# A change to a kernel

A Trainium2 kernel in raw Bass. Each change is traced through the code before it is run; then its result is given, and at the end why.

## The inputs

From the reference program:

~~~python
kernel_name = 'mk_gnn_resnorm_d1_gnn_r32_a27dbc'
_drawn_inputs = setup_inputs
def setup_inputs(seed: int=0):
    np.random.seed(seed)
    _w = jnp.asarray
    def _rec_inputs():
        import jax
        import jax.numpy as jnp
        _gk = jax.random.key(seed)
        x = -0.000202 + 1 * jax.random.normal(jax.random.fold_in(_gk, 1), (25000, 256), jnp.float32)
        src = jax.random.randint(jax.random.fold_in(_gk, 2), (12500,), 0, 25000, jnp.int32)
        dst = jax.random.randint(jax.random.fold_in(_gk, 3), (12500,), 0, 25000, jnp.int32)
        _o = jnp.argsort(dst, stable=True)
        src = src[_o]
        dst = dst[_o]
        edge_attr_256 = -5.16925e-05 + 1.00005 * jax.random.normal(jax.random.fold_in(_gk, 11), (12500, 256), jnp.float32)
        return (x, src, dst, edge_attr_256)
    x, src, dst, edge_attr_256 = _rec_inputs()
    def _L0_gnn_setup():
        import jax, jax.numpy as jnp
        import numpy as np
        N, E, F = (25000, 12500, 256)
        EPS = 1e-05
        def _bn(h, gamma, beta):
            mu = jnp.mean(h, axis=0)
            var = jnp.var(h, axis=0)
            return (h - mu) * jax.lax.rsqrt(var + EPS) * gamma + beta
        key = jax.random.key(seed)
        ks = jax.random.split(key, 8)
        def w(k, shape):
            return jax.random.normal(k, shape, jnp.float32) * 0.05
        return {'x': jax.random.normal(ks[0], (N, F), jnp.float32), 'edge_index': jax.random.randint(ks[1], (2, E), 0, N, dtype=jnp.int32), 'edge_attr': jax.random.normal(ks[2], (E, F), jnp.float32), 'w_full1': w(ks[3], (F, 3 * F)), 'b_full1': jnp.zeros((F,), jnp.float32), 'w_full2': w(ks[4], (F, F)), 'b_full2': jnp.zeros((F,), jnp.float32), 'w_n1': w(ks[5], (F, 3 * F)), 'b_n1': jnp.zeros((F,), jnp.float32), 'w_n2': w(ks[6], (F, F)), 'b_n2': jnp.zeros((F,), jnp.float32), 'gamma_int': jnp.ones((F,), jnp.float32), 'beta_int': jnp.zeros((F,), jnp.float32), 'gamma_bn': jnp.ones((F,), jnp.float32), 'beta_bn': jnp.zeros((F,), jnp.float32)}
    _L0_gnn_all = _L0_gnn_setup()
    _L0_gnn_in = {k: v for k, v in _L0_gnn_all.items() if k in ('w_full1', 'b_full1', 'w_full2', 'b_full2', 'w_n1', 'b_n1', 'w_n2', 'b_n2', 'gamma_int', 'beta_int', 'gamma_bn', 'beta_bn')}
    del _L0_gnn_all
    return {'x': x, 'src': src, 'dst': dst, 'edge_attr_256': edge_attr_256, 'L0_gnn_w_full1': _L0_gnn_in['w_full1'], 'L0_gnn_b_full1': _L0_gnn_in['b_full1'], 'L0_gnn_w_full2': _L0_gnn_in['w_full2'], 'L0_gnn_b_full2': _L0_gnn_in['b_full2'], 'L0_gnn_w_n1': _L0_gnn_in['w_n1'], 'L0_gnn_b_n1': _L0_gnn_in['b_n1'], 'L0_gnn_w_n2': _L0_gnn_in['w_n2'], 'L0_gnn_b_n2': _L0_gnn_in['b_n2'], 'L0_gnn_gamma_int': _L0_gnn_in['gamma_int'], 'L0_gnn_beta_int': _L0_gnn_in['beta_int'], 'L0_gnn_gamma_bn': _L0_gnn_in['gamma_bn'], 'L0_gnn_beta_bn': _L0_gnn_in['beta_bn']}
def setup_inputs(seed=0):
    import zlib
    import numpy as np
    out = dict(_drawn_inputs(seed))
    spreads = {'L0_gnn_b_full1': (0.0, 0.8),
     'L0_gnn_b_full2': (0.0, 0.8),
     'L0_gnn_b_n1': (0.0, 0.295),
     'L0_gnn_b_n2': (0.0, 0.1),
     'L0_gnn_gamma_int': (1.0, 0.6),
     'L0_gnn_beta_int': (0.0, 0.8),
     'L0_gnn_gamma_bn': (1.0, 0.2),
     'L0_gnn_beta_bn': (0.0, 0.1)}
    factors = {}
    for name, (base, spread) in spreads.items():
        noise = np.random.default_rng([zlib.crc32(name.encode()), seed]).standard_normal(out[name].shape)
        drawn = base * np.exp(spread * noise) if base else spread * noise
        out[name] = jnp.asarray(drawn.astype(out[name].dtype))
    for name, factor in factors.items():
        out[name] = (out[name] * factor).astype(out[name].dtype)
    return out
~~~

## The kernel

This version passes the check below. Parts that the changes do not touch are left out, as marked.

~~~python
from contextlib import ExitStack
import concourse.bass as bass
from concourse import mybir
F32 = mybir.dt.float32
F32R = mybir.dt.float32r
I32 = mybir.dt.int32
ALU = mybir.AluOpType
ACT = mybir.ActivationFunctionType
P = 128
EPS = 1e-5
def in_order(eng, body, pieces, ring):
    for first, count in pieces:
        looped = count // ring * ring if count >= 2 * ring else 0
        if looped:
            with eng.Fori(0, looped // ring) as i:
                for u in range(ring):
                    s = first + u
                    body(i * ring + s, s % ring, i + s // ring)
        for s in range(first + looped, first + count):
            body(s, s % ring, s // ring)
def gnn_program(nc, x, src, dst, edge_attr, w_full1, b_full1, w_full2, b_full2,
                w_n1, b_n1, w_n2, b_n2, gamma_int, beta_int, gamma_bn, beta_bn, out):
    N, F = x.shape
# ... lines 24 to 26 left out
    TG = 4
    GE = TG * P
    G = E // GE
# ... lines 30 to 34 left out
    TR = (N + DUMP + 1023) // 1024 * 1024
    ZR = TR // (G + 1) // P
    assert ZR * P * (G + 1) == TR
    RJ = 5
    NJ = N // P
    C = NJ // RJ
    assert C * RJ == NJ
    NTAIL = N - NJ * P
    NMAIN = NJ * P
    RES = 24
    HM = MC * GE + TG * F
    hm_dram = nc.dram_tensor("hm_dram", (G + 1, P, HM), F32, kind="Internal").ap()
    table = nc.dram_tensor("node_table", (TR, F), F32, kind="Internal").ap()
# ... lines 48 to 53 left out
    def sem(name):
        return ctx.enter_context(nc.semaphore(name))
    def rows_of(g):
        return [P] * TG if not (isinstance(g, int) and g == G) else TAIL
    with ctx:
        def keep(name, shape, dt=F32):
            return ctx.enter_context(nc.sbuf_tensor(name, shape, dt))
        bank = ctx.enter_context(nc.psum_tensor("bank", [P, 8, 512], F32))
        ident = keep("ident", [P, P])
        ones = keep("ones", [P, P])
# ... lines 64 to 69 stand in the diff
        passed = {n: sem("passed_" + n) for n in ("sp", "act", "dve", "pool")}
        def pass_waits(eng, n):
            eng.sem_inc(passed[n], 1)
        def bn_coefficients(dve, mean, var, gamma, beta, scale, shift, step, var_done, std_done):
            n = [0]
            def link(ins):
                n[0] += 1
                ins.then_inc(step, 1)
                dve.wait_ge(step, n[0])
            dve.tensor_scalar(var, var, 0.0, EPS, ALU.max, ALU.add).then_inc(var_done, 1)
            dve.wait_ge(std_done, 1)
            link(dve.reciprocal(var, var))
            link(dve.tensor_tensor(scale, var, gamma, ALU.mult))
            link(dve.tensor_tensor(mean, mean, scale, ALU.mult))
            link(dve.tensor_tensor(shift, beta, mean, ALU.subtract))
        def bn_std(act, var, var_done, std_done):
            act.wait_ge(var_done, 1)
            act.activation(var, var, ACT.Sqrt).then_inc(std_done, 1)
        with ExitStack() as s1:
            def sb(name, shape, dt=F32):
                return s1.enter_context(nc.sbuf_tensor(name, shape, dt))
# ... lines 91 to 106 left out
            before = sb("before", [P, GE])
# ... lines 108 to 116 left out
            c_ident, c_ones, c_mask = sem("c_ident"), sem("c_ones"), sem("c_mask")
            c_zero, c_idx = sem("c_zero"), sem("c_idx")
            idx_in, w_in, vec_in = sem("idx_in"), sem("w_in"), sem("vec_in")
            idx_float, idx_turned, idx_ready = sem("idx_float"), sem("idx_turned"), sem("idx_ready")
            w_turned, w_hi, w_lo = sem("w_turned"), sem("w_hi"), sem("w_lo")
            cur_ready = sem("cur_ready")
            land_x = [sem("land_x0"), sem("land_x1")]
            land_e = [sem("land_e0"), sem("land_e1")]
            drow_in = [sem("drow_in0"), sem("drow_in1")]
            turned, hi_ready, lo_ready = sem("turned"), sem("hi_ready"), sem("lo_ready")
# ... lines 127 to 144 left out
            def _(sp):
# ... lines 146 to 151 left out
                def load_rows(g, slot):
                    rows = rows_of(g)
# ... lines 154 to 169 left out
                for to, v in ((b2c, b2[H]), (gamma_c, gamma_int), (beta_c, beta_int)):
                    sp.dma_start(to[:, :], v.rearrange("(c m) -> m c", m=P), allow_slow_non_contiguous=True).then_inc(vec_in, 16)
                for to, v in ((b2b, b2[M]), (gamma_row, gamma_bn), (beta_row, beta_bn)):
                    sp.dma_start(to[:, :], v.rearrange("(o f) -> o f", o=1).to_broadcast([P, F])).then_inc(vec_in, 16)
                load_rows(1, 1)
                sp.wait_ge(c_zero, 1)
                def store(g, slot):
                    sp.wait_ge(taken[H], g * 2 + 2)
                    pass_waits(sp, "sp")
                    sp.wait_ge(taken[M], g * 2 + 2)
                    pass_waits(sp, "sp")
                    sp.dma_start(hm_dram[bass.ds(g, 1), :, :].rearrange("o p n -> (o p) n"),
                                 hm[:, slot, :]).then_inc(stored[slot], 16)
                def body(g, slot, turn):
                    sp.dma_start(table[bass.ds(g * (P * ZR), P * ZR), :].rearrange("(p j) f -> p j f", p=P),
                                 zero[:, :].unsqueeze(1).to_broadcast([P, ZR, F])).then_inc(zeroed, 16)
                    if not (isinstance(g, int) and g == 0):
                        store(g - 1, 1 - slot)
                    if not (isinstance(g, int) and g + 2 > G):
                        sp.wait_ge(turned, KC * g + KC)
                        pass_waits(sp, "sp")
                        sp.wait_ge(counted, g + 1)
                        pass_waits(sp, "sp")
                        load_rows(g + 2, slot)
# ... lines 194 to 205 left out
            def _(pool):
                pool.memset(idx_raw[:, :, :], 0).then_inc(c_idx, 1)
                pool.memset(ident[:, :], 0.0).then_inc(c_ident, 1)
                pool.wait_ge(c_ident, 1)
                pool.affine_select(out=ident[:, :], in_=ident[:, :], compare_op=ALU.not_equal, fill=1.0, base=0,
# ... lines 211 to 216 stand in the diff
                    pool.wait_ge(cur_ready, g + 1)
                    pass_waits(pool, "pool")
                    for kind in range(2):
                        for t, r in enumerate(rows_of(g)):
                            pool.indirect_dma_start(
# ... lines 222 to 231 left out
                pool.iota(lane[:, :, :], pattern=[[0, G + 1], [P, TG]], base=N, channel_multiplier=1).then_inc(lane_made, 1)
                def body(g, slot, turn):
                    if not (isinstance(g, int) and g + 2 > G):
                        pool.wait_ge(turned, KC * g + KC)
                        gather(g + 2, slot)
                in_order(pool, body, [(0, 1), (1, G - 4), (G - 3, 2)], 2)
            @block.scalar
            def _(act):
                for u, (layer, b, k) in enumerate(units):
                    act.wait_ge(w_turned, u + 1)
                    to = (w1hl if layer == 1 else w2hl)[0][:, b, k, :]
                    act.activation(to, bank[:, TURN + u % 2, 0:F], ACT.Copy).then_inc(w_hi, 1)
                act.wait_ge(vec_in, 16 * 8)
                def round_chunk(g, k):
# ... lines 246 to 249 left out
                    act.activation(xT[0][:, k, 0:n], bank[:, TURN + k % 2, 0:n], ACT.Copy).then_inc(hi_ready, 1)
# ... lines 251 to 270 left out
                def body(g, slot, turn):
                    silu(g, H)
                    if not (isinstance(g, int) and g == G):
                        for k in range(KC):
                            round_chunk(g + 1, k)
                    silu(g, M)
                    take_h(g, slot, turn)
# ... lines 278 to 282 left out
            def _(dve):
# ... lines 284 to 312 left out
                def take_m(g, slot):
                    rows = rows_of(g)
# ... lines 315 to 335 left out
                def count_earlier(g, slot, turn):
                    rows = rows_of(g)
# ... lines 338 to 349 left out
                def body(g, slot, turn):
                    split(g, H)
                    if not (isinstance(g, int) and g == 0):
                        take_m(g - 1, 1 - slot)
                        count_h(g - 1, 1 - slot)
                    if not (isinstance(g, int) and g == G):
                        for k in range(KC):
                            rest_chunk(g + 1, k)
                    split(g, M)
                    count_earlier(g, slot, turn)
# ... lines 360 to 386 left out
            def _(pe):
# ... lines 388 to 400 left out
                def turn_chunk(g, k, slot, turn):
                    rows = rows_of(g)
# ... lines 403 to 409 left out
                    kind, half = divmod(k, F // P)
# ... lines 411 to 441 left out
                def layer2_m(g):
                    rows = rows_of(g)
# ... lines 444 to 456 left out
                def body(g, slot, turn):
                    for k in range(KC):
                        layer1(g, H, k)
                    if not (isinstance(g, int) and g == 0):
                        layer2_m(g - 1)
                    for k in range(KC):
                        layer1(g, M, k)
                        if not (isinstance(g, int) and g == G):
                            turn_chunk(g + 1, k, 1 - slot, turn + slot)
                    layer2_h(g)
# ... lines 467 to 471 left out
        with ExitStack() as s2:
            def sb(name, shape, dt=F32):
                return s2.enter_context(nc.sbuf_tensor(name, shape, dt))
# ... lines 475 to 478 left out
            msg = sb("msg", [P, 2, TG, F])
            msg_hl = [sb("msg_hi", [P, 2, TG, F], F32R), sb("msg_lo", [P, 2, TG, F], F32R)]
# ... lines 481 to 483 left out
            group_in = [sem(f"group_in{i}") for i in range(R2)]
            scored, score_turned, msg_ready = sem("scored"), sem("score_turned"), sem("msg_ready")
            msg_hi_ready, msg_lo_ready, same_ready = sem("msg_hi_ready"), sem("msg_lo_ready"), sem("same_ready")
            combined, sums_ready, added = sem("combined"), sem("sums_ready"), sem("added")
            cur2_ready = sem("cur2_ready")
            same_at = [sum(range(b + 1)) * P for b in range(TG)]
            block = s2.enter_context(nc.Block())
            def is_first(g, n=1):
                return isinstance(g, int) and g < n
            def parts_of(g):
                rows = rows_of(g)
                return [(P, slice(0, TG))] if len(rows) == TG else [(r, slice(t, t + 1)) for t, r in enumerate(rows)]
            def edge_banks(first, par):
                return bank[:, first + 2 * par:first + 2 * par + 2, :].rearrange("p b (t f) -> p (b t) f", t=2)
            @block.sync
            def _(sp):
                def load(g, slot):
                    rows = rows_of(g)
# ... lines 502 to 513 left out
                                     .to_broadcast([P, REST])).then_inc(group_in[slot], 16)
                for g in range(R2):
                    load(g, g)
                def body(g, slot, turn):
                    sp.wait_ge(same_ready, g + 1)
# ... lines 519 to 525 stand in the diff
                    par = slot % 2
                    if not is_first(g, 2):
                        dve.wait_ge(msg_lo_ready, g - 1)
                    dve.wait_ge(score_turned, g + 1)
# ... lines 530 to 536 stand in the diff
                    if not is_first(g, 2):
                        dve.wait_ge(combined, g - 1)
                    for b, r in enumerate(rows):
                        n = min((b + 1) * P, GE if len(rows) == TG else REST)
# ... lines 541 to 543 left out
                def low(g, slot):
                    par = slot % 2
# ... lines 546 to 550 left out
                def body(g, slot, turn):
                    low(g, slot)
                    if not (isinstance(g, int) and g == G):
                        message(g + 1, (slot + 1) % R2, turn + (slot + 1) // R2)
                        compare(g + 1, (slot + 1) % R2)
# ... lines 556 to 559 left out
            def _(act):
                def score_of(g, slot, turn):
                    rows = rows_of(g)
                    n = GE if len(rows) == TG else REST
                    act.wait_ge(group_in[slot], turn * 32 + (32 if len(rows) == TG else 64))
# ... lines 565 to 570 left out
                def high(g, slot):
                    par = slot % 2
                    act.wait_ge(msg_ready, g + 1)
                    if not is_first(g, 2):
                        act.wait_ge(combined, g - 1)
                    for r, ts in parts_of(g):
                        last = act.activation(msg_hl[0][0:r, par, ts, :], msg[0:r, par, ts, :], ACT.Copy)
                    last.then_inc(msg_hi_ready, 1)
                def take_sums(g, slot):
                    par = slot % 2
                    act.wait_ge(combined, g + 1)
                    if not is_first(g, 2):
                        act.wait_ge(added, 64 * g - 64)
                    for r, ts in parts_of(g):
# ... lines 585 to 594 stand in the diff
                high(0, 0)
                in_order(act, body, [(0, 2), (2, G - 4), (G - 2, 3)], R2)
            @block.tensor
            def _(pe):
# ... lines 599 to 609 stand in the diff
                    rows, par = rows_of(g), slot % 2
                    pe.wait_ge(same_ready, g + 1)
                    pe.wait_ge(msg_lo_ready, g + 1)
                    if not is_first(g, 2):
                        pe.wait_ge(sums_ready, g - 1)
                    for a, ra in enumerate(rows):
                        for b in range(a, len(rows)):
                            for v in range(2):
                                last = pe.matmul(edge_banks(0, par)[0:ra, a, :],
# ... lines 619 to 643 stand in the diff
                            in_=sums[0:r, slot, t, :], in_offset=None, compute_op=ALU.add).then_inc(added, 16)
                in_order(pool, body, [(0, 1), (1, G - 2), (G - 1, 2)], 2)
                pool.wait_ge(added, 64 * G + 16 * len(TAIL))
        with ExitStack() as s3:
            def sb(name, shape, dt=F32):
                return s3.enter_context(nc.sbuf_tensor(name, shape, dt))
            R = 3
            RT = 2 * R
            W = RJ * F
# ... lines 653 to 655 left out
            xr = sb("xr", [P, R, W])
            ob = sb("ob", [P, R, W])
            unread = sb("unread", [P, W], mybir.dt.bfloat16)
            tail_t = sb("tail_t", [P, F])
            tail_x = sb("tail_x", [P, F])
            tail_o = sb("tail_o", [P, F])
            row_sum = sb("row_sum", [P, RT, RJ])
            row_sq = sb("row_sq", [P, RT, RJ])
            row_mean = sb("row_mean", [P, RT, RJ])
            row_var = sb("row_var", [P, RT, RJ])
            row_rstd = sb("row_rstd", [P, RT, RJ])
            row_shift = sb("row_shift", [P, RT, RJ])
            table_v = table[0:NMAIN, :].rearrange("(p c j) f -> p c (j f)", p=P, c=C)
# ... lines 669 to 675 stand in the diff
                return v[:, bass.ds(c, 1), :].rearrange("p o n -> p (o n)")
            ahead = (RES - 1 - 3) // RT * RT
            PIECES = [(0, 3), (3, ahead), (3 + ahead, RES - 1 - ahead),
                      (RES + 2, (C - 1 - RES - 2) // RT * RT)]
            PIECES.append((sum(PIECES[-1]), C - sum(PIECES[-1])))
            stays = {}
            def chunks_in_order(eng, body):
                for first, count in PIECES:
                    stays["now"] = first < RES
                    in_order(eng, body, [(first, count)], RT)
            def in_res(c):
                return c < RES if isinstance(c, int) else stays["now"]
            def kept(c, slot, part=slice(0, W)):
                if in_res(c):
                    return res[:, bass.ds(c, 1), part].rearrange("p o n -> p (o n)")
# ... lines 691 to 777 stand in the diff
            tail_ready, tail_stored, tail_step, tail_std = sem("tail_ready"), sem("tail_stored"), sem("tail_step"), sem("tail_std")
# ... lines 779 to 784 stand in the diff
                def body(c, slot, turn):
                    if not is_first(c, R):
                        sp.wait_ge(y_ready, c - R + 1)
                        pass_waits(sp, "sp")
                    sp.dma_start(xr[:, slot % R, :], chunk(x_v, c)).then_inc(x_in[slot % R], 16)
# ... lines 790 to 798 stand in the diff
                sp.wait_ge(tail_ready, 1)
                sp.dma_start(out[NMAIN:N, :], tail_o[0:NTAIL, :]).then_inc(tail_stored, 16)
                sp.wait_ge(tail_stored, 16)
                for i in range(R):
                    sp.wait_ge(out_done[i], 16 * ((C - i + R - 1) // R))
            @block.tensor
            def _(pe):
                sums_pe(pe)
                pe.wait_ge(shift_ready, 1)
# ... lines 808 to 821 stand in the diff
                def scale(c, slot, turn):
                    if not in_res(c):
# ... lines 824 to 873 stand in the diff
                    s[0] += 1
# ... lines 875 to 880 stand in the diff
                link(dve.tensor_tensor(tt, tt, n_shift[0:n, :], ALU.add))
                link(dve.tensor_tensor(tt, tt, tail_x[0:n, :], ALU.add))
                link(dve.scalar_tensor_tensor(out=tt, in0=tt, scalar=0.0, in1=tail_x[0:n, :],
                                              op0=ALU.max, op1=ALU.add, accum_out=total))
                link(dve.scalar_tensor_tensor(out=tail_o[0:n, :], in0=tt, scalar=1.0, in1=tt,
                                              op0=ALU.mult, op1=ALU.mult, accum_out=squares))
                link(dve.tensor_scalar(mean, total, 1.0 / F, None, ALU.mult))
                link(dve.tensor_tensor(var, mean, mean, ALU.mult))
                link(dve.scalar_tensor_tensor(out=var, in0=squares, scalar=1.0 / F, in1=var, op0=ALU.mult, op1=ALU.subtract))
                dve.tensor_scalar(var, var, 0.0, EPS, ALU.max, ALU.add).then_inc(tail_var, 1)
# ... lines 891 to 893 left out
                dve.tensor_scalar(tail_o[0:n, :], tt, rstd, None, ALU.mult).then_inc(tail_ready, 1)
            @block.scalar
            def _(act):
                sums_act(act)
                def squares(c, slot):
                    act.wait_ge(y_ready, c + 1)
                    if not is_first(c, 1):
                        act.wait_ge(y_squared, c)
                    pass_waits(act, "act")
                    for j in range(RJ):
                        last = act.activation(unread[:, row(j)], kept(c, slot, row(j)), ACT.Square,
                                              accum_out=row_sq[:, slot, j:j + 1])
                    last.then_inc(y_squared, 1)
                def root(c, slot):
                    act.wait_ge(var_ready, c + 1)
                    act.activation(row_var[:, slot, :], row_var[:, slot, :], ACT.Sqrt).then_inc(std_ready, 1)
                def norm(c, slot, turn):
                    act.wait_ge(coef, c + 1)
# ... lines 912 to 923 stand in the diff
                    squares(c, slot)
                    if not is_first(c, 3):
                        put(c - 3, (slot + RT - 3) % RT)
                    if not is_first(c, 1):
                        root(c - 1, (slot + RT - 1) % RT)
                    if not is_first(c, 2):
                        norm(c - 2, (slot + RT - 2) % RT, turn - (1 if slot < 2 else 0))
# ... lines 931 to 958 left out
~~~

## The check

Each version is built for the chip and then run in the instruction-level simulator with its race detector on. The run must end, and the outputs must be finite and agree with the reference within bounds. A version can fail by a data race, a semaphore race, a deadlock, NaN or inf, wrong values, a read of memory that it has not written, or a refusal by the build. The simulator fills memory that was never written with NaN and refuses most reads of bytes that still belong to an earlier tile. The race detector takes semaphore waits and drains, with what follows from them, as order. Queue order serves between TensorE's matmuls and transposes, except in the row-tile case below; on another engine it does not order a compute instruction's write after an earlier compute instruction's read, whatever the distance. It also counts as data races, when nothing orders them, two engines on one PSUM bank and 32-partition quadrant, reads included; two matmuls from different row tiles of one tiling mode into one bank and quadrant; and two Pool instructions in which different Q7 cores both read or both write the same 16 partitions, the cores being counted from each operand's start partition. A wait on an engine's compute instruction covers its earlier compute instructions. Most reads of SBUF or PSUM bytes last written under another tensor's name are refused, padding included.

## Change 1, to the kernel above

~~~diff
--- before.py
+++ after.py
@@ -64,6 +64,7 @@
         dst_col = keep("dst_col", [P, (G + 1) * TG])
         scatter_idx = keep("scatter_idx", [P, (G + 1) * TG], I32)
         earlier = keep("earlier", [P, (G + 1) * TG])
+        ones_r = keep("ones_r", [P, P], F32R)
         h_scale, h_shift = keep("h_scale", [P, MC]), keep("h_shift", [P, MC])
         n_scale, n_shift = keep("n_scale", [P, F]), keep("n_shift", [P, F])
         gamma_row, beta_row = keep("gamma_row", [P, F]), keep("beta_row", [P, F])
@@ -211,6 +212,7 @@
                                    pattern=[[-1, P]], channel_multiplier=1).then_inc(c_ident, 1)
                 pool.memset(zero[:, :], 0.0).then_inc(c_zero, 1)
                 pool.memset(ones[:, :], 1.0).then_inc(c_ones, 1)
+                pool.memset(ones_r[:, :].bitcast(F32), 1.0).then_inc(c_ones, 1)
                 def gather(g, slot):
                     n = len(rows_of(g))
                     pool.tensor_copy(cur[:, slot, :, 0:n], idx[:, :, bass.ds(g * TG, n)]).then_inc(cur_ready, 1)
@@ -519,7 +521,7 @@
                     pass_waits(sp, "sp")
                     load(g + R2, slot)
                 in_order(sp, body, [(0, G - R2), (G - R2, 1)], R2)
-            SC = 4
+            SC, CS = 4, 6
             @block.vector
             def _(dve):
                 def message(g, slot, turn):
@@ -530,7 +532,7 @@
                     for r, ts in parts_of(g):
                         k = TG if r == P and ts.stop == TG else 1
                         m = hm2[0:r, slot, MC * GE:HM].rearrange("p (t f) -> p t f", f=F)[:, ts, :]
-                        last = dve.tensor_tensor(msg[0:r, par, ts, :], edge_banks(SC, par)[0:r, ts, :], m, ALU.mult)
+                        last = dve.tensor_tensor(msg[0:r, par, ts, :], edge_banks(SC, 0)[0:r, ts, :], m, ALU.mult)
                     last.then_inc(msg_ready, 1)
                 def compare(g, slot):
                     rows = rows_of(g)
@@ -585,10 +587,10 @@
                         last = act.activation(sums[0:r, par, ts, :], edge_banks(0, par)[0:r, ts, :], ACT.Copy)
                     last.then_inc(sums_ready, 1)
                 def body(g, slot, turn):
+                    if not (isinstance(g, int) and g + 1 > G):
+                        high(g + 1, slot + 1)
                     if not (isinstance(g, int) and g + 2 > G):
                         score_of(g + 2, (slot + 2) % R2, turn + (slot + 2) // R2)
-                    if not (isinstance(g, int) and g + 1 > G):
-                        high(g + 1, slot + 1)
                     take_sums(g, slot)
                 score_of(0, 0, 0)
                 score_of(1, 1, 0)
@@ -599,11 +601,11 @@
                 def turn_scores(g, slot):
                     par = slot % 2
                     pe.wait_ge(scored, g + 1)
-                    if not is_first(g, 2):
-                        pe.wait_ge(msg_ready, g - 1)
+                    if not is_first(g, 1):
+                        pe.wait_ge(msg_ready, g)
                     for c in range(MC):
                         for t, r in enumerate(rows_of(g)):
-                            last = pe.transpose(edge_banks(SC, par)[0:r, t, c * P:(c + 1) * P],
+                            last = pe.transpose(edge_banks(SC, 0)[0:r, t, c * P:(c + 1) * P],
                                                 score[:, par, c, t * P:t * P + r], ident[:, :])
                     last.then_inc(score_turned, 1)
                 def combine(g, slot):
@@ -619,25 +621,30 @@
                                                  same[0:rows[b], par, same_at[b] + a * P:same_at[b] + a * P + ra],
                                                  msg_hl[v][0:rows[b], par, b, :],
                                                  start=(b == a and v == 0), stop=(b == len(rows) - 1 and v == 1))
+                    for b, r in enumerate(rows):
+                        for v in range(2):
+                            last = pe.matmul(bank[:, CS, 0:F], ones_r[0:r, :], msg_hl[v][0:r, par, b, :],
+                                             start=(is_first(g, 1) and b == 0 and v == 0),
+                                             stop=(isinstance(g, int) and g == G and b == len(rows) - 1 and v == 1))
                     last.then_inc(combined, 1)
                 def body(g, slot, turn):
+                    if not (isinstance(g, int) and g + 1 > G):
+                        turn_scores(g + 1, 1 - slot)
                     combine(g, slot)
-                    if not (isinstance(g, int) and g + 2 > G):
-                        turn_scores(g + 2, slot)
                 turn_scores(0, 0)
-                turn_scores(1, 1)
                 in_order(pe, body, [(0, 2), (2, G - 4), (G - 2, 3)], 2)
             @block.gpsimd
             def _(pool):
                 def body(g, slot, turn):
                     rows = rows_of(g)
-                    if not is_first(g, 1):
-                        pool.wait_ge(added, 64 * g)
                     pool.tensor_copy(cur2[:, slot, 0:len(rows)], scatter_idx[:, bass.ds(g * TG, len(rows))]).then_inc(cur2_ready, 1)
                     pool.wait_ge(cur2_ready, g + 1)
                     pass_waits(pool, "pool")
                     pool.wait_ge(sums_ready, g + 1)
                     pass_waits(pool, "pool")
+                    if not is_first(g, 1):
+                        pool.wait_ge(added, 64 * g)
+                        pass_waits(pool, "pool")
                     for t, r in enumerate(rows):
                         pool.indirect_dma_start(
                             out=table, out_offset=bass.IndirectOffsetOnAxis(ap=cur2[0:r, slot, t:t + 1], axis=0),
@@ -669,7 +676,6 @@
             x_v = x[0:NMAIN, :].rearrange("(p c j) f -> p c (j f)", p=P, c=C)
             out_v = out[0:NMAIN, :].rearrange("(p c j) f -> p c (j f)", p=P, c=C)
             acc2 = sb("acc2", [P, W])
-            ones_r = sb("ones_r", [64, P], F32R)
             shift_hl = sb("shift_hl", [64, 2 * F], F32R)
             n_mean, n_var = sb("n_mean", [P, F]), sb("n_var", [P, F])
             def chunk(v, c):
@@ -691,87 +697,75 @@
                 return tr[:, slot % RT, part]
             def row(j):
                 return slice(j * F, (j + 1) * F)
-            if True:
-                t_in = [sem(f"t_in{i}") for i in range(RT)]
-                tail_in, sq_ready, sq_summed = sem("tail_in"), sem("sq_ready"), sem("sq_summed")
-                col_summed, tail_sq, sq_zero = sem("col_summed"), sem("tail_sq"), sem("sq_zero")
-                n_step, shift_ready = sem("n_step"), sem("shift_ready")
-                cols_ready, bn2, bn2_var, bn2_std = sem("cols_ready"), sem("bn2"), sem("bn2_var"), sem("bn2_std")
-                def sums_sp(sp):
-                    sp.dma_start(tail_t[0:NTAIL, :], table[NMAIN:N, :]).then_inc(tail_in, 16)
-                    sp.dma_start(tail_x[0:NTAIL, :], x[NMAIN:N, :]).then_inc(tail_in, 16)
-                    def body(c, slot, turn):
-                        if not is_first(c, RT):
-                            sp.wait_ge(sq_ready, c - RT + 1)
-                            sp.wait_ge(col_summed, c - RT + 1)
-                            pass_waits(sp, "sp")
-                        sp.dma_start(kept(c, slot), chunk(table_v, c)).then_inc(t_in[slot], 16)
-                    stays["now"] = True
-                    in_order(sp, body, [(0, RT), (RT, RES - RT)], RT)
-                    stays["now"] = False
-                    in_order(sp, body, [(RES, C - RES)], RT)
-                def sums_act(act):
-                    def body(c, slot, turn):
-                        act.wait_ge(t_in[slot], turn * 16 + 16)
-                        if not is_first(c, R):
-                            act.wait_ge(sq_summed, c - R + 1)
-                        pass_waits(act, "act")
-                        act.activation(ob[:, slot % R, :], kept(c, slot), ACT.Square).then_inc(sq_ready, 1)
-                    chunks_in_order(act, body)
-                    act.wait_ge(tail_in, 32)
-                    act.activation(tail_o[0:NTAIL, :], tail_t[0:NTAIL, :], ACT.Square).then_inc(tail_sq, 1)
-                    bn_std(act, n_var[:, :], bn2_var, bn2_std)
-                def sums_dve(dve):
-                    dve.memset(ones_r[:, :].bitcast(F32), 1.0)
-                    dve.memset(shift_hl[:, :].bitcast(F32), 0.0)
-                    dve.memset(acc2[:, :], 0.0).then_inc(sq_zero, 1)
-                    dve.wait_ge(sq_zero, 1)
-                    def body(c, slot, turn):
-                        dve.wait_ge(sq_ready, c + 1)
-                        if not is_first(c, 1):
-                            dve.wait_ge(sq_summed, c)
-                        dve.tensor_tensor(acc2[:, :], acc2[:, :], ob[:, slot % R, :], ALU.add).then_inc(sq_summed, 1)
-                    chunks_in_order(dve, body)
-                    dve.wait_ge(cols_ready, 1)
-                    dve.tensor_scalar(n_mean[:, :], bank[:, 0, 0:F], 1.0 / N, None, ALU.mult).then_inc(n_step, 1)
-                    dve.wait_ge(n_step, 1)
-                    dve.tensor_tensor(n_var[:, :], n_mean[:, :], n_mean[:, :], ALU.mult).then_inc(n_step, 1)
-                    dve.wait_ge(n_step, 2)
-                    dve.scalar_tensor_tensor(out=n_var[:, :], in0=bank[:, 1, 0:F], scalar=1.0 / N, in1=n_var[:, :],
-                                             op0=ALU.mult, op1=ALU.subtract).then_inc(n_step, 1)
-                    dve.wait_ge(n_step, 3)
-                    bn_coefficients(dve, n_mean[:, :], n_var[:, :], gamma_row[:, :], beta_row[:, :],
-                                    n_scale[:, :], n_shift[:, :], bn2, bn2_var, bn2_std)
-                    for half in range(2):
-                        to = slice(half * F, (half + 1) * F)
-                        for r in (0, 32):
-                            last = dve.tensor_copy(shift_hl[r:r + 1, to], n_shift[r:r + 1, :])
-                    last.then_inc(n_step, 1)
-                    dve.wait_ge(n_step, 4)
-                    for half in range(2):
-                        to = slice(half * F, (half + 1) * F)
-                        last = dve.tensor_tensor(shift_hl[32:33, to], n_shift[32:33, :],
-                                                 shift_hl[32:33, to].bitcast(F32), ALU.subtract)
-                    last.then_inc(shift_ready, 1)
-                def sums_pe(pe):
-                    def body(c, slot, turn):
-                        pe.wait_ge(t_in[slot], turn * 16 + 16)
-                        for j in range(RJ):
-                            last = pe.matmul(bank[:, 0, 0:F], ones[:, :], kept(c, slot, row(j)),
-                                             start=(is_first(c, 1) and j == 0), stop=False)
-                        last.then_inc(col_summed, 1)
-                    chunks_in_order(pe, body)
-                    pe.wait_ge(tail_in, 32)
-                    pe.matmul(bank[:, 0, 0:F], ones[0:NTAIL, :], tail_t[0:NTAIL, :], start=False, stop=True)
-                    pe.wait_ge(tail_sq, 1)
-                    pe.matmul(bank[:, 1, 0:F], ones[0:NTAIL, :], tail_o[0:NTAIL, :], start=True, stop=False)
-                    pe.wait_ge(sq_summed, C)
-                    for j in range(RJ):
-                        last = pe.matmul(bank[:, 1, 0:F], ones[:, :], acc2[:, row(j)], start=False, stop=(j == RJ - 1))
-                    last.then_inc(cols_ready, 1)
+            t_in = [sem(f"t_in{i}") for i in range(RT)]
+            tail_in, sq_ready, sq_summed = sem("tail_in"), sem("sq_ready"), sem("sq_summed")
+            tail_sq, sq_zero = sem("tail_sq"), sem("sq_zero")
+            n_step, shift_ready = sem("n_step"), sem("shift_ready")
+            cols_ready, bn2, bn2_var, bn2_std = sem("cols_ready"), sem("bn2"), sem("bn2_var"), sem("bn2_std")
+            def sums_sp(sp):
+                sp.dma_start(tail_t[0:NTAIL, :], table[NMAIN:N, :]).then_inc(tail_in, 16)
+                sp.dma_start(tail_x[0:NTAIL, :], x[NMAIN:N, :]).then_inc(tail_in, 16)
+                def body(c, slot, turn):
+                    if not is_first(c, RT):
+                        sp.wait_ge(sq_ready, c - RT + 1)
+                        pass_waits(sp, "sp")
+                    sp.dma_start(kept(c, slot), chunk(table_v, c)).then_inc(t_in[slot], 16)
+                stays["now"] = True
+                in_order(sp, body, [(0, RT), (RT, RES - RT)], RT)
+                stays["now"] = False
+                in_order(sp, body, [(RES, C - RES)], RT)
+            def sums_act(act):
+                def body(c, slot, turn):
+                    act.wait_ge(t_in[slot], turn * 16 + 16)
+                    if not is_first(c, R):
+                        act.wait_ge(sq_summed, c - R + 1)
+                    pass_waits(act, "act")
+                    act.activation(ob[:, slot % R, :], kept(c, slot), ACT.Square).then_inc(sq_ready, 1)
+                chunks_in_order(act, body)
+                act.wait_ge(tail_in, 32)
+                act.activation(tail_o[0:NTAIL, :], tail_t[0:NTAIL, :], ACT.Square).then_inc(tail_sq, 1)
+                bn_std(act, n_var[:, :], bn2_var, bn2_std)
+            def sums_dve(dve):
+                dve.memset(shift_hl[:, :].bitcast(F32), 0.0)
+                dve.memset(acc2[:, :], 0.0).then_inc(sq_zero, 1)
+                dve.wait_ge(sq_zero, 1)
+                def body(c, slot, turn):
+                    dve.wait_ge(sq_ready, c + 1)
+                    if not is_first(c, 1):
+                        dve.wait_ge(sq_summed, c)
+                    dve.tensor_tensor(acc2[:, :], acc2[:, :], ob[:, slot % R, :], ALU.add).then_inc(sq_summed, 1)
+                chunks_in_order(dve, body)
+                dve.wait_ge(cols_ready, 1)
+                dve.tensor_scalar(n_mean[:, :], bank[:, CS, 0:F], 1.0 / N, None, ALU.mult).then_inc(n_step, 1)
+                dve.wait_ge(n_step, 1)
+                dve.tensor_tensor(n_var[:, :], n_mean[:, :], n_mean[:, :], ALU.mult).then_inc(n_step, 1)
+                dve.wait_ge(n_step, 2)
+                dve.scalar_tensor_tensor(out=n_var[:, :], in0=bank[:, 1, 0:F], scalar=1.0 / N, in1=n_var[:, :],
+                                         op0=ALU.mult, op1=ALU.subtract).then_inc(n_step, 1)
+                dve.wait_ge(n_step, 3)
+                bn_coefficients(dve, n_mean[:, :], n_var[:, :], gamma_row[:, :], beta_row[:, :],
+                                n_scale[:, :], n_shift[:, :], bn2, bn2_var, bn2_std)
+                for half in range(2):
+                    to = slice(half * F, (half + 1) * F)
+                    for r in (0, 32):
+                        last = dve.tensor_copy(shift_hl[r:r + 1, to], n_shift[r:r + 1, :])
+                last.then_inc(n_step, 1)
+                dve.wait_ge(n_step, 4)
+                for half in range(2):
+                    to = slice(half * F, (half + 1) * F)
+                    last = dve.tensor_tensor(shift_hl[32:33, to], n_shift[32:33, :],
+                                             shift_hl[32:33, to].bitcast(F32), ALU.subtract)
+                last.then_inc(shift_ready, 1)
+            def sums_pe(pe):
+                pe.wait_ge(tail_sq, 1)
+                pe.matmul(bank[:, 1, 0:F], ones[0:NTAIL, :], tail_o[0:NTAIL, :], start=True, stop=False)
+                pe.wait_ge(sq_summed, C)
+                for j in range(RJ):
+                    last = pe.matmul(bank[:, 1, 0:F], ones[:, :], acc2[:, row(j)], start=False, stop=(j == RJ - 1))
+                last.then_inc(cols_ready, 1)
             x_in = [sem(f"x_in{i}") for i in range(R)]
             t_again = [sem(f"t_again{i}") for i in range(RT)]
-            xb_ready, t_scaled, z_ready = sem("xb_ready"), sem("t_scaled"), sem("z_ready")
+            t_scaled, z_ready, normed_dve = sem("t_scaled"), sem("z_ready"), sem("normed_dve")
             y_ready, y_squared, small = sem("y_ready"), sem("y_squared"), sem("small")
             var_ready, std_ready, inverse, coef, normed = sem("var_ready"), sem("std_ready"), sem("inverse"), sem("coef"), sem("normed")
             out_done = [sem(f"out_done{i}") for i in range(R)]
@@ -779,6 +773,7 @@
             tail_var = sem("tail_var")
             block = s3.enter_context(nc.Block())
             XB = [0, 3]
+            NA = 3
             @block.sync
             def _(sp):
                 sums_sp(sp)
@@ -790,9 +785,9 @@
                     if not in_res(c):
                         if isinstance(c, int) and c < RES + RT:
                             sp.wait_ge(sq_ready, C)
-                            sp.wait_ge(col_summed, C)
                         else:
                             sp.wait_ge(normed, c - RT + 1)
+                            sp.wait_ge(normed_dve, c - RT + 1)
                         pass_waits(sp, "sp")
                         sp.dma_start(tr[:, slot, :], chunk(table_v, c)).then_inc(t_again[slot], 16)
                 chunks_in_order(sp, body)
@@ -808,14 +803,19 @@
                 def body(c, slot, turn):
                     pe.wait_ge(x_in[slot % R], turn * 32 + 16 * (slot // R) + 16)
                     if not is_first(c, 2):
-                        pe.wait_ge(z_ready, c - 1)
+                        pe.wait_ge(y_ready, c - 1)
                     for b in range((W + 511) // 512):
                         n = min(512, W - b * 512)
                         o = bank[:, XB[slot % 2] + b, 0:n]
                         pe.matmul(o, ident[:, :], xr[:, slot % R, b * 512:b * 512 + n], start=True, stop=False)
-                        last = pe.matmul(o, ones_r[:, :], shift_hl[:, 0:n], start=False, stop=True)
-                    last.then_inc(xb_ready, 1)
-                in_order(pe, body, [(0, 2), (2, C - 2)], RT)
+                        pe.matmul(o, ones_r[0:64, :], shift_hl[:, 0:n], start=False, stop=False)
+                    pe.wait_ge(t_scaled, c + 1)
+                    for b in range((W + 511) // 512):
+                        n = min(512, W - b * 512)
+                        last = pe.matmul(bank[:, XB[slot % 2] + b, 0:n], ident[:, :], kept(c, slot, slice(b * 512, b * 512 + n)),
+                                         start=False, stop=True)
+                    last.then_inc(z_ready, 1)
+                chunks_in_order(pe, body)
             @block.vector
             def _(dve):
                 sums_dve(dve)
@@ -824,50 +824,68 @@
                         dve.wait_ge(t_again[slot], (turn - RES // RT) * 16 + 16)
                     t = kept(c, slot).rearrange("p (j f) -> p j f", f=F)
                     dve.tensor_tensor(t, t, n_scale[:, :].unsqueeze(1).to_broadcast([P, RJ, F]), ALU.mult).then_inc(t_scaled, 1)
-                def add(c, slot):
-                    dve.wait_ge(t_scaled, c + 1)
-                    dve.wait_ge(xb_ready, c + 1)
-                    b0 = XB[slot % 2]
-                    dve.tensor_tensor(kept(c, slot), kept(c, slot),
-                                      bank[:, b0:b0 + 3, :].rearrange("p b n -> p (b n)")[:, 0:W], ALU.add).then_inc(z_ready, 1)
-                def relu_add(c, slot):
+                def relu_add(c, slot, between):
+                    z = bank[:, XB[slot % 2]:XB[slot % 2] + 3, :].rearrange("p b n -> p (b n)")
                     dve.wait_ge(z_ready, c + 1)
                     for j in range(RJ):
-                        y = kept(c, slot, row(j))
-                        last = dve.scalar_tensor_tensor(out=y, in0=y, scalar=0.0, in1=xr[:, slot % R, row(j)],
+                        last = dve.scalar_tensor_tensor(out=kept(c, slot, row(j)), in0=z[:, row(j)], scalar=0.0,
+                                                        in1=xr[:, slot % R, row(j)],
                                                         op0=ALU.max, op1=ALU.add, accum_out=row_sum[:, slot, j:j + 1])
-                    last.then_inc(y_ready, 1)
-                def variance(c, slot):
-                    dve.wait_ge(y_squared, c + 1)
+                        if j == RJ - 1:
+                            last.then_inc(y_ready, 1)
+                        elif between:
+                            between[j]()
+                def variance_steps(c, slot):
                     mean, var = row_mean[:, slot, :], row_var[:, slot, :]
-                    dve.tensor_scalar(mean, row_sum[:, slot, :], 1.0 / F, None, ALU.mult).then_inc(small, 1)
-                    dve.wait_ge(small, 3 * c + 1)
-                    dve.tensor_tensor(var, mean, mean, ALU.mult).then_inc(small, 1)
-                    dve.wait_ge(small, 3 * c + 2)
-                    dve.scalar_tensor_tensor(out=var, in0=row_sq[:, slot, :], scalar=1.0 / F, in1=var,
-                                             op0=ALU.mult, op1=ALU.subtract).then_inc(small, 1)
-                    dve.wait_ge(small, 3 * c + 3)
-                    dve.tensor_scalar(var, var, 0.0, EPS, ALU.max, ALU.add).then_inc(var_ready, 1)
+                    def mean_of():
+                        dve.tensor_scalar(mean, row_sum[:, slot, :], 1.0 / F, None, ALU.mult).then_inc(small, 1)
+                    def mean_squared():
+                        dve.wait_ge(small, 3 * c + 1)
+                        dve.tensor_tensor(var, mean, mean, ALU.mult).then_inc(small, 1)
+                    def variance():
+                        dve.wait_ge(y_squared, c + 1)
+                        dve.wait_ge(small, 3 * c + 2)
+                        dve.scalar_tensor_tensor(out=var, in0=row_sq[:, slot, :], scalar=1.0 / F, in1=var,
+                                                 op0=ALU.mult, op1=ALU.subtract).then_inc(small, 1)
+                    def guarded():
+                        dve.wait_ge(small, 3 * c + 3)
+                        dve.tensor_scalar(var, var, 0.0, EPS, ALU.max, ALU.add).then_inc(var_ready, 1)
+                    return [mean_of, mean_squared, variance, guarded]
                 def invert(c, slot):
                     dve.wait_ge(std_ready, c + 1)
                     dve.reciprocal(row_rstd[:, slot, :], row_var[:, slot, :]).then_inc(inverse, 1)
+                def shift_of(c, slot):
                     dve.wait_ge(inverse, c + 1)
                     dve.scalar_tensor_tensor(out=row_shift[:, slot, :], in0=row_mean[:, slot, :], scalar=-1.0,
                                              in1=row_rstd[:, slot, :], op0=ALU.mult, op1=ALU.mult).then_inc(coef, 1)
+                def norm(c, slot, turn):
+                    dve.wait_ge(coef, c + 1)
+                    if not is_first(c, R):
+                        dve.wait_ge(out_done[slot % R], turn * 32 + 16 * (slot // R))
+                    pass_waits(dve, "dve")
+                    for j in range(NA, RJ):
+                        last = dve.tensor_scalar(ob[:, slot % R, row(j)], kept(c, slot, row(j)), row_rstd[:, slot, j:j + 1],
+                                                 row_shift[:, slot, j:j + 1], ALU.mult, ALU.add)
+                    last.then_inc(normed_dve, 1)
                 def body(c, slot, turn):
+                    two_back = c - 2, (slot + RT - 2) % RT
+                    if not is_first(c, 2):
+                        invert(*two_back)
                     if not (isinstance(c, int) and c == C - 1):
                         scale(c + 1, (slot + 1) % RT, turn + (slot + 1) // RT)
                     if not is_first(c, 2):
-                        invert(c - 2, (slot + RT - 2) % RT)
-                    add(c, slot)
-                    relu_add(c, slot)
-                    if not is_first(c, 1):
-                        variance(c - 1, (slot + RT - 1) % RT)
+                        shift_of(*two_back)
+                    relu_add(c, slot, [] if is_first(c, 1) else variance_steps(c - 1, (slot + RT - 1) % RT))
+                    if not is_first(c, 2):
+                        norm(*two_back, turn - (1 if slot < 2 else 0))
                 scale(0, 0, 0)
                 chunks_in_order(dve, body)
-                invert(C - 2, (C - 2) % RT)
-                variance(C - 1, (C - 1) % RT)
-                invert(C - 1, (C - 1) % RT)
+                for step in variance_steps(C - 1, (C - 1) % RT):
+                    step()
+                for c in (C - 2, C - 1):
+                    invert(c, c % RT)
+                    shift_of(c, c % RT)
+                    norm(c, c % RT, c // RT)
                 n = NTAIL
                 s = [0]
                 def link(ins):
@@ -875,6 +893,7 @@
                     ins.then_inc(tail_step, 1)
                     dve.wait_ge(tail_step, s[0])
                 dve.wait_ge(normed, C)
+                dve.wait_ge(normed_dve, C)
                 total, squares, mean, var, rstd = (v[0:n, 0, 0:1] for v in (row_sum, row_sq, row_mean, row_var, row_rstd))
                 tt = tail_t[0:n, :]
                 link(dve.tensor_tensor(tt, tt, n_scale[0:n, :], ALU.mult))
@@ -912,12 +931,13 @@
                     if not is_first(c, R):
                         act.wait_ge(out_done[slot % R], turn * 32 + 16 * (slot // R))
                     pass_waits(act, "act")
-                    for j in range(RJ):
+                    for j in range(NA):
                         last = act.activation(ob[:, slot % R, row(j)], kept(c, slot, row(j)), ACT.Identity,
                                               bias=row_shift[:, slot, j:j + 1], scale=row_rstd[:, slot, j:j + 1])
                     last.then_inc(normed, 1)
                 def put(c, slot):
                     act.wait_ge(normed, c + 1)
+                    act.wait_ge(normed_dve, c + 1)
                     pass_waits(act, "act")
                     act.dma_start(chunk(out_v, c), ob[:, slot % R, :]).then_inc(out_done[slot % R], 16)
                 def body(c, slot, turn):
~~~

### Trace

1. Hunks in order.
- `ones_r` becomes a kept [128,128] F32R tensor (512 bytes per partition), written by a Pool memset that adds a second increment to `c_ones`.
- `CS = 6` is named. `message` reads score banks 4 and 5 only (`edge_banks(SC, 0)`).
- ACT's phase-2 body runs `high(g+1)` before `score_of(g+2)`.
- `turn_scores` writes banks 4 and 5 and waits `msg_ready >= g`. `combine` adds matmuls into bank 6. The PE body turns g+1 first.
- Pool's `added` wait moves below the `cur2` copy.
- Phase 3 drops its own `ones_r`, the column sums and `col_summed`; `n_mean` reads bank 6.
- Phase 3 moves the addition of t*scale to PE. `relu_add` reads PSUM, the variance steps are interleaved into it, and DVE normalises rows 3 and 4 (`normed_dve`).

2. `ones_r`: is it written before it is read, under its own name? Pool writes all 128 partitions in the first block. The readers are in later blocks. The F32 bitcast memset is the form the DVE used before. A waiter on `c_ones` at 1 would be met by the `ones` memset, which is earlier on the same Pool queue.

3. Score banks. `turn_scores(g)` waits `msg_ready >= g`, so message g-1 has finished reading banks 4 and 5. At g=1 that is `msg_ready` 1, which is message(0). `message(g)` waits `score_turned >= g+1`. So PE and DVE alternate on the banks. ACT's `take_sums` reads banks 0 to 3 only, and bank 6 has PE alone.

4. Does phase 2 lock up?
- PE body g starts with turn_scores(g+1). It needs `scored` g+2, given by ACT's prologue or body g-1, and `msg_ready` g+1, given by DVE body g-1.
- DVE body g then runs low(g), which needs high(g) from ACT body g-1, and message(g+1), which needs that turn.
- ACT body g runs high(g+1), which needs message(g+1) and `combined` g from PE body g-1. Then come score_of(g+2) and take_sums(g), which needs combine(g).
- compare(g+1) needs `combined` g.

Trip 0: turn(0), message(0), high(0), turn(1), low(0), message(1), high(1), combine(0). Every arrow points backward, and g=G skips the turn. The waits of lines 565 to 570 are not shown; a wait for turn g before score slot g%2 is reused would be met.

5. Bank 6 accumulation. G = 12500 // 512 = 24, with tail rows 128 and 84. Pieces (0,2) and (22,3) are unrolled, so g=0 is an integer and `start` is true only at g=0, b=0, v=0. The looped piece 2..21 has start false. The PSUM page of the Trainium skill says a start clears only its own bank; transposes go to 4 and 5 and sums to 0..3, so nothing clears bank 6. The output covers all 128 partitions. `combined` sits on the last of these matmuls, so overwriting `msg_hl` after `combined` also covers the new reads.

Is the sum the right one? Every edge's message, hi plus lo, is added once. The table starts at zero and the scatter puts each group's combined message on one real row, with repeats sent to dump rows from N up. The column sum over N rows is therefore the same number.

6. Pool: the copy for g overwrites `cur2` slot g%2, last read by the DMAs of g-2. Body g-1 waited `added >= 64*(g-1)`, which includes group g-2. At g=2 this is 64, from body 1. Group g's scatter still waits 64*g before it is issued.

7. Phase 3 sums. With `col_summed` gone, only ACT reads the loaded chunks, and `sq_ready` covers it. `tail_t` and `tail_x` reach DVE through `tail_in` 32, `tail_sq`, PE and `cols_ready`. DVE reads bank 6 after `cols_ready`; the block change follows phase 2.

8. PE in phase 3. Even chunks use banks 0..2, odd chunks 3..5. Body c waits `y_ready >= c-1`, so relu_add(c-2) has left the banks. Then x, shift and scaled t accumulate, and `z_ready` follows. relu_add(c) takes one PSUM and one SBUF input, which is legal, and overwrites kept(c) after PE has read it. Here scale(c) lies in DVE body c-1, so no cycle arises. `xr` is reloaded after `y_ready` c-2, which covers the PE read as well.

9. The pieces are (0,3), (3,18), (21,5), (26,12), (38,1), with C=39. In loop 26, two_back begins at 24, so `tr` is right; in loop 3, c+1 ends at 21, so `res` is right. SP reloads `tr` after `normed` and `normed_dve`, c-5 each. At c=24 it waits `sq_ready` C.

10. DVE norm(c-2) writes rows 3 and 4 of `ob`, ACT rows 0..2. Both wait `out_done` for chunk c-5, whose put lies in ACT body c-2. The put waits both counts. `row_rstd` is rewritten by invert six chunks later, whose `std_ready` comes from ACT after a put that waited `normed_dve`. At the end norm(37) needs put(34) in ACT body 37, and norm(38) needs put(35) in body 38, so no lock is seen.

11. `mean_of` has no wait of its own and reads `row_sum`, written by relu_add(c-1). Is it ordered? For c >= 2, invert(c-2) waits `std_ready` c-1, from ACT root(c-2), after squares(c-1), which waited `y_ready` c. That orders it. For c=1 there is no invert, and z_ready 2 needs only scale(1), issued before relu_add(0). Between the write and mean_of(0) stand scale(2) and relu_add(1)'s first row. For chunk 38 two norm instructions stand between, and their `coef` wait is older.

So these two are read-after-write pairs by DVE queue alone. The VectorE page of the Trainium skill reports that one intervening DVE op removes the stale read, and both have two. The check's plain statement denies queue order for a write after a read, whatever the distance; this is the other direction.

12. Other write-after-read pairs on DVE: `row_mean` is rewritten after shift_of, closed by `coef`; `row_sum` after mean_of, closed by `small`; `ob` after the sums, closed by `sq_summed`, PE and `cols_ready`. The tail's `row_sum` and `row_rstd` come after `normed_dve` C.

13. Weighing: no lock, wrong sum or bank clash is found. The open risk is mean_of for chunks 0 and 38, a possible data race if the detector takes nothing but semaphores between DVE instructions; the two instructions in between speak for order. The riskiest new access otherwise is bank 6 across groups, closed by the start condition. The forecast is a pass, with a data race as the alternative.

Verdict before the run: it passes the check (chance of passing: 60 in 100).

### Result

The version failed with a data race.

~~~text
RaceCondition: Single-core race (core 0)
READ(row_sum) without proper synchronization with prior op WRITE(row_sum) which is DVE instruction #789, but this READ is only synchronized with DVE instructions through #788.
Prior Instruction I-3915 : DVE TensorScalarPtr wait:S[z_ready]>=1 out=[dt.float32@res_set:[[30720, 128], [1, 256]], dt.float32@row_sum_set:[[30, 128], [1, 1]]] in=[dt.float32@bank_set:[[4096, 128], [1, 256]], 0, dt.float32@xr_set:[[3840, 128], [1, 256]]] op0=AluOpType.max reverse0=False op1=AluOpType.add reverse1=False apply_transpose=False is_tensor_scalar_addr=False is_scalar_tensor_tensor=True is_tensor_tensor_scan=False negate_second_output=False 
Current Instruction I-3923 : DVE TensorScalarPtr out=[dt.float32@row_mean_set:[[30, 128], [1, 5]]] in=[dt.float32@row_sum_set:[[30, 128], [1, 5]], 0.00390625] op0=AluOpType.mult reverse0=False op1=AluOpType.bypass reverse1=False apply_transpose=False is_tensor_scalar_addr=False is_scalar_tensor_tensor=False is_tensor_tensor_scan=False negate_second_output=False  update:S[small]++1
~~~

## Trying a fix

Step 11 found it. WRITE #789 is the row-0 `accum_out` of relu_add(0); the READ is `mean_of` for chunk 0. relu_add(1)'s `z_ready` wait covers DVE only through scale(1), likely #788. Chunk 38 is equally open, so `mean_of` itself must wait on `y_ready`.

~~~diff
--- before.py
+++ after.py
@@ -839,4 +839,5 @@
                     mean, var = row_mean[:, slot, :], row_var[:, slot, :]
                     def mean_of():
+                        dve.wait_ge(y_ready, c + 1)
                         dve.tensor_scalar(mean, row_sum[:, slot, :], 1.0 / F, None, ALU.mult).then_inc(small, 1)
                     def mean_squared():
~~~

`y_ready` at c+1 comes from the last row of relu_add(c), and a wait on it covers the four earlier rows, so all five `row_sum` columns are ordered before `mean_of`, for chunks 0 and 38 too. That increment is always earlier in the DVE queue, and no later one can precede the wait, so neither a lock nor a semaphore race arises. The remaining risk is a second fault later in phase 3 that this one hid; recounted waits show none. Chance of passing: 87 in 100.

The patched version passed the check.

The run confirms that the wait in `mean_of` closes the race and that no second fault stood behind it; it was not run on a chip. The patch cures the fault. For chunks 1 to 37 `invert` already gives that order, so there the wait only restates it, and the interleaving stays whole. Since every chunk shares `mean_of`, chunk 38 after the loop is mended too, though no run tested it alone.

## Why change 1 failed

The check's own text decides: the race detector takes semaphore waits and drains, with what follows from them, as order, and between compute instructions of one engine it grants queue order only for TensorE's matmuls and transposes, the row-tile case apart. Before the change, `variance` began with `dve.wait_ge(y_squared, c + 1)`, which follows `y_ready` through ACT's `squares`. The change moved that wait to the third step, behind the read.

For a chip the matter is unclear. The VectorE page of the Trainium skill says that DRAIN does not make a same-engine read-after-write safe, yet reports that one intervening DVE op removed the stale read it measured.

The trace in hindsight. Step 11 found the exact pair, and chunk 38 as well, and traced correctly that `z_ready` 2 needs only `scale(1)`. It then set the finding aside because two DVE instructions lie between. That took a chip measurement as the detector's rule, and read the statement about a write after an earlier read as if it allowed queue order for a read after a write. The wait that stood at the head of the old `variance` showed one thing that had ordered the read; the old `z_ready`, raised by DVE's own `add`, was another.

Step 13 repeated the error by calling this a mere risk. It named no second fault, and the patched version's pass shows none.

To carry over. When a sequence of VectorE steps is interleaved with other work and its leading wait moves to a later step, check each step now ahead of that wait for its own order after the writer, by a semaphore path or a drain, in the first and last trips too. Intervening DVE instructions do not count as order for this race detector.
